# A change to a kernel

A Trainium2 kernel in raw Bass. Each change is traced through the code before it is run; then its result is given, and at the end why.

## The inputs

From the reference program:

~~~python
kernel_name = 'mk_xattn_ffn_d2_seqx_r4_8068d3'
~~~

The reference program's inputs, by name, type and shape:

~~~text
x: float32 [4, 512, 256]
ctx_1024: float32 [4, 512, 256]
mask_Bx1xSxS2_ik1: int32 [4, 1, 512, 512]
L0_xattn_wq: float32 [256, 256]
L0_xattn_bq: float32 [256]
L0_xattn_wk: float32 [256, 256]
L0_xattn_bk: float32 [256]
L0_xattn_wv: float32 [256, 256]
L0_xattn_bv: float32 [256]
L0_xattn_wo: float32 [256, 256]
L0_xattn_bo: float32 [256]
L0_xattn_pos_bias: float32 [512, 512]
L0_xattn_gamma: float32 [256]
L0_xattn_beta: float32 [256]
L0_xattn_w1: float32 [256, 1024]
L0_xattn_b1: float32 [1024]
L0_xattn_w2: float32 [1024, 256]
L0_xattn_b2: float32 [256]
L0_ffn_router_w: float32 [256, 64]
L0_ffn_router_b: float32 [64]
L0_ffn_w1: float32 [64, 256, 64]
L0_ffn_b1: float32 [64, 64]
L0_ffn_w2: float32 [64, 64, 256]
L0_ffn_b2: float32 [64, 256]
L0_ffn_sw1: float32 [2, 256, 512]
L0_ffn_sb1: float32 [2, 512]
L0_ffn_sw2: float32 [2, 512, 256]
L0_ffn_sb2: float32 [2, 256]
L1_xattn_Wq: float32 [256, 256]
L1_xattn_bq: float32 [256]
L1_xattn_Wk: float32 [256, 256]
L1_xattn_bk: float32 [256]
L1_xattn_Wv: float32 [256, 256]
L1_xattn_bv: float32 [256]
L1_xattn_Wo: float32 [256, 256]
L1_xattn_bo: float32 [256]
L1_ffn_w1: float32 [1024, 256]
L1_ffn_b1: float32 [1024]
L1_ffn_w2: float32 [256, 1024]
L1_ffn_b2: float32 [256]
~~~

## The kernel

This version passes the check below. Parts that the changes do not touch are left out, as marked.

~~~python
# ... lines 1 to 4 stand in the diff
FR = mybir.dt.float32r
BF16 = mybir.dt.bfloat16
I32 = mybir.dt.int32
ALU = mybir.AluOpType
ACT = mybir.ActivationFunctionType
AX = mybir.AxisListType
ds = bass.ds
P = 128
B, T, D, H = 4, 512, 256, 1024
C = D // P
NT = B * T // P
TT = T // P
HT = H // P
E, K_TOP, HE = 64, 8, 64
GR = E * HE // H
EG = E // GR
HEADS, HD = 16, 16
HPB = 4
BAND = 64
EPS = 1e-5
NEG = -(2.0 ** 100)
PASSES = ((0, 0), (1, 0), (0, 1))
class Shared:
    pass
class Chain:
    def __init__(self, eng, sem, start, per, passed=None):
        self.eng, self.sem, self.start, self.per, self.passed, self.k = eng, sem, start, per, passed, 0
    def inc(self, ins):
        self.k += 1
        ins.then_inc(self.sem, 1)
    def wait(self):
        self.eng.wait_ge(self.sem, self.start + self.k)
    def hold(self):
        self.wait()
        self.eng.sem_inc(self.passed, 1)
# ... lines 40 to 46 left out
class Norm:
    def __init__(self, sb, sem, name):
# ... lines 49 to 55 left out
        self.passed = sem("pool_passed")
# ... lines 57 to 62 left out
def norm_apply(dve, nm, n, chain, src, dst):
    dve.wait_ge(nm.root, n + 1)
    for tt in range(TT):
        chain.inc(dve.tensor_scalar(dst(tt), src(tt), nm.mv[:, tt, 0:1], nm.rstd[:, tt:tt + 1],
                                    ALU.subtract, ALU.mult))
def norm_scaled(dve, nm, n, chain, src, mid, gamma, shift, dst):
    dve.wait_ge(nm.root, n + 1)
    for tt in range(TT):
        chain.inc(dve.scalar_tensor_tensor(out=mid(tt), in0=src(tt), scalar=nm.mv[:, tt, 0:1], in1=gamma,
                                           op0=ALU.subtract, op1=ALU.mult))
    chain.wait()
    for tt in range(TT):
        chain.inc(dve.scalar_tensor_tensor(out=dst(tt), in0=mid(tt), scalar=nm.rstd[:, tt:tt + 1], in1=shift(tt),
                                           op0=ALU.mult, op1=ALU.add))
def norm_pool(pool, nm, n, power):
    pool.wait_ge(nm.stats, n * TT + TT)
    pool.sem_inc(nm.passed, 1)
# ... lines 80 to 89 left out
def turn_pe(pe, tn, n, src, ident):
    pe.wait_ge(tn.ready, n + 1)
    for c in range(C):
        pe.wait_ge(tn.lo, n * C + c + 1)
        for tt in range(TT):
            last = pe.transpose(tn.banks[c][:, tt * P:(tt + 1) * P], src(tt)[:, c * P:(c + 1) * P], ident)
        last.then_inc(tn.turned, 1)
def turn_act(act, tn, n, hi):
    for c in range(C):
        act.wait_ge(tn.turned, n * C + c + 1)
        act.activation(hi(c), tn.banks[c][:, :], ACT.Copy).then_inc(tn.hi, 1)
def turn_dve(dve, tn, n, hi, lo):
    for c in range(C):
        dve.wait_ge(tn.hi, n * C + c + 1)
        dve.tensor_tensor(lo(c), tn.banks[c][:, :], f(hi(c)), ALU.subtract).then_inc(tn.lo, 1)
def products(pe, out, lhs, rhs, chunks=C, passes=PASSES, start=True, stop=True, skip=False):
    n, m = 0, chunks * len(passes)
    for c in range(chunks):
        for a, b in passes:
            last = pe.matmul(out, lhs(a, c), rhs(b, c), start=start and n == 0, stop=stop and n == m - 1,
                             skip_group_check=skip)
            n += 1
    return last
RING = 4
LAG = 2
class Mlp:
    def __init__(self, sb, ps, sem, name, groups, gated=0):
        self.groups, self.gated = groups, gated
        self.hid = [ps(f"{name}_hid{i}", [P, T], F32) for i in range(2)]
        self.y = [ps(f"{name}_y{i}", [P, 2 * D], F32) for i in range(2)]
# ... lines 120 to 128 stand in the diff
        self.hi_gated = sem(name + "_hi_gated")
        self.hi_plain = sem(name + "_hi_plain")
        self.split = sem(name + "_split")
        self.h_used = sem(name + "_h_used")
        self.y_used = sem(name + "_y_used")
class Tile:
    def __init__(self, q, i, s, first=False):
        self.first = first
        self.q, self.i, self.t, self.n = q, i, s, q * B * HT + i * HT + s
        if s >= HT:
            self.i, self.t = i + 1, s - HT
def mlp_stream(eng, m, step, batch_end=None):
    for s in range(LAG):
        step(Tile(0, 0, s, s == 0), Tile(0, 0, s - 1) if s else None, None)
    def batch(q, i, peeled):
        def at(s):
            if not peeled or s < HT:
                return Tile(q, i, s)
            return Tile(q + 1, 0, s - HT, s == HT) if q + 1 < m.groups else None
        for s in range(LAG, HT + LAG):
            step(at(s), at(s - 1), at(s - LAG))
        if batch_end is not None:
            batch_end(q, i)
    for q in range(m.groups):
# ... lines 153 to 159 stand in the diff
            if new_group is not None and cur.first:
                new_group(cur.q)
            pe.wait_ge(m.activated, cur.n + 1)
# ... lines 163 to 171 stand in the diff
            if t == 0:
                pe.wait_ge(m.y_used, back.q * B + back.i + 1)
            for tt in range(TT):
                last = products(pe, m.y[tt // 2][:, (tt % 2) * D:(tt % 2 + 1) * D],
                                lambda a, c: m.h[a][:, t % RING, tt * P:(tt + 1) * P], lambda b, c: w2(b, t), chunks=1,
                                passes=p2, start=t == 0 and tt % 2 == 0, stop=t == HT - 1, skip=True)
            last.then_inc(m.h_used, 1)
    mlp_stream(pe, m, step)
def mlp_act(act, m, func, bias, scale=None):
    act.sem_inc(m.activated, 2)
    def step(cur, prev, _):
# ... lines 183 to 195 stand in the diff
def mlp_dve(dve, m, add_y):
# ... lines 197 to 203 stand in the diff
        if prev.q < m.gated:
            dve.wait_ge(m.hi_gated, prev.n + 1)
        else:
            dve.wait_ge(m.hi_plain, prev.n + 1 - m.gated * B * HT)
        dve.tensor_tensor(m.h[1][:, r, :], src, f(m.h[0][:, r, :]), ALU.subtract).then_inc(m.split, 1)
    def step(cur, prev, _):
        if prev is not None and prev.q >= m.gated:
            low(prev)
        if cur is not None:
# ... lines 213 to 221 stand in the diff
                dve.tensor_copy(m.h[0][:, r, :], m.hs[:, cur.t % 2, :]).then_inc(m.hi_plain, 1)
        if prev is not None and prev.q < m.gated:
            low(prev)
    def batch_end(q, i):
        dve.wait_ge(m.h_used, Tile(q, i, HT).n + RING)
        for j in range(2):
            last = add_y(q, i, j, m.y[j][:, :].rearrange("p (t d) -> p t d", d=D))
        last.then_inc(m.y_used, 1)
    mlp_stream(dve, m, step, batch_end)
COLS = {"bq0": C, "bk0": C, "bv0": C, "b1_0": HT, "rb": 1, "eb1": GR * HT, "sb1": HT, "bq1": C, "bk1": C,
        "b1_1": HT}
ROWS = ("bo0", "gamma", "beta", "b2_0", "sb2a", "sb2b", "bv1", "bo1", "b2_1")
def col_at(name, j=0):
    names = list(COLS)
    return sum(COLS[n] for n in names[:names.index(name)]) + j
def tile_of(buf, i):
    return lambda tt: buf[:, ds(i * TT + tt, 1), :].rearrange("p a d -> p (a d)")
def own(buf):
    return lambda tt: buf[:, tt, :]
def split_dma(sp, s, dst, srcs):
    for j, src in enumerate(srcs):
        sp.dma_start(dst[:, j], src.rearrange("(c p) n -> p c n", p=P)).then_inc(s, 16)
def build(nc, a, out):
    with ExitStack() as whole:
        def maker(stack):
            def sb(name, shape, dt):
                return stack.enter_context(nc.sbuf_tensor(name, shape, dt))
            def ps(name, shape, dt):
                return stack.enter_context(nc.psum_tensor(name, shape, dt))
            return sb, ps
# ... lines 252 to 259 stand in the diff
        g.x_res = sb("x_res", [P, NT, D], F32)
        g.xT = [sb(f"xT_{p}", [P, C, B * T], FR) for p in "hl"]
        g.ident = sb("ident", [P, P], F32)
        g.power = sb("power", [P, TT], F32)
        g.cols = sb("cols", [P, sum(COLS.values())], F32)
        g.rows = sb("rows", [P, len(ROWS), D], F32)
        g.w_stage = sb("w_stage", [P, 2, 2 * H], F32)
        g.consts = sem("constants_loaded")
        g.w_staged = sem("w_stage_loaded")
        g.w_split = sem("w_split")
        g.col = lambda name, j=0: g.cols[:, col_at(name, j):col_at(name, j) + 1]
        g.row = lambda name: g.rows[:, ROWS.index(name), :]
        g.xT_of = lambda i: (lambda q, c: g.xT[q][:, c, ds(i * T, T)])
        g.W1, g.W2 = [], []
        def group_buffers(stack, k):
            gsb, _ = maker(stack)
            g.W1.append([gsb(f"W1_{k}{p}", [P, C, H], FR) for p in "hl"])
            g.W2.append([gsb(f"W2_{k}{p}", [P, HT, D], FR) for p in "hl"])
# ... lines 278 to 289 stand in the diff
                    router_phase(nc, g, *maker(st2))
                with ExitStack() as st2:
                    moe_phase(nc, g, *maker(st2))
        with ExitStack() as st1:
            attention_phase(nc, g, *maker(st1))
        with ExitStack() as st1:
            sb1, ps1 = maker(st1)
            g.S1 = sb1("S1", [P, C, H], FR)
            g.S2 = sb1("S2", [P, HT, D], FR)
            g.alpha1 = sb1("alpha1", [P, HT], F32)
            g.alpha2 = sb1("alpha2", [P, D], F32)
            with ExitStack() as st2:
                binary_phase(nc, g, *maker(st2))
            ffn1_phase(nc, g, sb1, ps1)
def group_dma(sp, g, k):
    if k:
        sp.wait_ge(g.w_split, 4 * k)
    name1, name2, at = (("w1_0", "w2_0", 0) if k == 0 else ("ew1", "ew2", (k - 1) * H) if k <= GR
                        else ("sw1", "sw2", 0) if k == GR + 1 else ("w1_1", "w2_1", 0))
    sp.dma_start(g.w_stage[:, 0, :].rearrange("p (c n) -> p c n", c=C),
                 g.a[name1][:, at:at + H].rearrange("(c p) n -> p c n", p=P)).then_inc(g.w_staged, 16)
    sp.dma_start(g.w_stage[:, 1, :].rearrange("p (t n) -> p t n", t=HT),
                 g.a[name2][at:at + H, :].rearrange("(t p) n -> p t n", p=P)).then_inc(g.w_staged, 16)
def group_split(pool, g, k):
    pool.wait_ge(g.w_staged, 32 * (k + 1))
    for j, w in enumerate((g.W1, g.W2)):
        hi, lo = (w[k % 2][q][:, :, :].rearrange("p a b -> p (a b)") for q in range(2))
        pool.tensor_copy(hi, g.w_stage[:, j, :]).then_inc(g.w_split, 1)
        pool.wait_ge(g.w_split, 4 * k + 2 * j + 1)
        pool.tensor_tensor(lo, g.w_stage[:, j, :], f(hi), ALU.subtract).then_inc(g.w_split, 1)
def group_weights(g, k):
    return (lambda q, c, t: g.W1[k % 2][q][:, c, t * P:(t + 1) * P]), (lambda q, t: g.W2[k % 2][q][:, t, :])
def aft_phase(nc, g, sb, ps):
    a, sem = g.a, g.sem
# ... lines 324 to 326 left out
    W = [sb(f"aft_w{p}", [P, 4, C, D], FR) for p in "hl"]
    pos = sb("aft_pos", [P, TT, T], F32)
    npm = sb("aft_npm", [P, TT], F32)
    ewT = [sb(f"aft_ewT{p}", [P, TT, T], FR) for p in "hl"]
    emb = sb("aft_emb", [P, TT, D], F32)
    embT = [sb(f"aft_embT{p}", [P, C, T], FR) for p in "hl"]
# ... lines 333 to 335 left out
    ekT = [sb(f"aft_ekT{p}", [P, TT, D], FR) for p in "hl"]
    ekvT = [sb(f"aft_ekvT{p}", [P, TT, D], FR) for p in "hl"]
    y, yT = ekv, embT
    z = pos[:, :, :].rearrange("p a b -> p (a b)")[:, 0:TT * D].rearrange("p (t d) -> p t d", d=D)
    TP = [ps(f"aft_tp{i}", [P, T], F32) for i in range(2)]
    KB = [ps(f"aft_k{i}", [P, T], F32) for i in range(2)]
    VB = [ps(f"aft_v{i}", [P, T], F32) for i in range(2)]
    QB = [ps(f"aft_q{i}", [P, T], F32) for i in range(2)]
    nm, tn = Norm(sb, sem, "aft"), Turn(sem, "aft", TP)
    s_x, s_w, s_pos, s_ctx = (sem("aft_" + n) for n in ("x_loaded", "w_loaded", "pos_loaded", "ctx_loaded"))
# ... lines 346 to 348 left out
    s_c, s_pass = sem("aft_dve_chain"), sem("dve_passed")
# ... lines 350 to 356 left out
    def n_attn(i, last=False):
        return 2 * i + (1 if last else 2)
    with nc.Block() as block:
        @block.sync
        def _(sp):
# ... lines 362 to 365 left out
            sp.dma_start(g.ident[:, :], a["ident"]).then_inc(g.consts, 16)
            sp.dma_start(g.rows[:, :, :].rearrange("p r d -> p (r d)"),
                         a["rows"].rearrange("r d -> (r d)").partition_broadcast(P)).then_inc(g.consts, 16)
            sp.dma_start(g.x_res[:, TT:, :], x[:, TT:]).then_inc(s_rest, 16)
            sp.dma_start(g.attn[:, TT:, :], ctx[:, TT:]).then_inc(s_rest, 16)
            group_dma(sp, g, 0)
            group_dma(sp, g, 1)
        @block.scalar
        def _(act):
            act.dma_start(pos[:, :, :], a["pos"].rearrange("(t p) n -> p t n", p=P)).then_inc(s_pos, 16)
            for j, n in enumerate(("wq0", "wk0", "wv0", "wo0")):
                act.dma_start(wst[:, j], a[n].rearrange("(c p) n -> p c n", p=P)).then_inc(s_w, 16)
            act.wait_ge(s_w, 64)
            act.activation(W[0][:, :, :, :], wst, ACT.Copy).then_inc(s_wh, 1)
# ... lines 380 to 383 left out
            for jc in range(TT):
                act.wait_ge(s_ewt, jc + 1)
                act.activation(ewT[0][:, jc, :], QB[jc % 2][:, :], ACT.Copy).then_inc(s_ewh, 1)
# ... lines 387 to 394 left out
            def main(i):
                for src, dst, inn, done in ((KB, ekT, s["ekT"], s["ekTh"]), (VB, ekvT, s["ekvT"], s["ekvTh"])):
                    for j in range(2):
                        act.wait_ge(inn, 2 * i + j + 1)
                        act.activation(dst[0][:, 2 * j:2 * j + 2, :], src[j][:, :].rearrange("p (t d) -> p t d", d=D),
                                       ACT.Copy).then_inc(done, 1)
                for c in range(C):
                    act.wait_ge(s["y"], 2 * i + c + 1)
                    act.activation(yT[0][:, c, :], y[:, c, :], ACT.Copy).then_inc(s["yh"], 1)
            exponentials(0)
            with act.Fori(0, B - 1) as i:
# ... lines 406 to 408 left out
                turn_act(act, tn, n_attn(i), lambda c: g.xT_of(i)(0, c))
            main(B - 1)
            turn_act(act, tn, n_attn(B - 1, True), lambda c: g.xT_of(B - 1)(0, c))
        @block.gpsimd
        def _(pool):
# ... lines 414 to 423 left out
            with pool.Fori(0, B - 1) as i:
# ... lines 425 to 428 left out
        def _(dve):
            dve.sem_inc(tn.lo, C)
# ... lines 431 to 434 left out
            def emb_add(i, n, ch):
                ch.wait()
                dve.tensor_tensor(emb[:, :, :], emb[:, :, :], g.attn[:, ds(i * TT, TT), :], ALU.add)\
                   .then_inc(tn.ready, 1)
                dve.wait_ge(tn.ready, n + 1)
                dve.sem_inc(s_pass, 1)
# ... lines 441 to 452 left out
            def weighted(i):
                for c in range(C):
                    dve.wait_ge(s["v"], 2 * i + c + 1)
                    dve.wait_ge(s["ek"], 2 * i + c + 1)
                    dve.scalar_tensor_tensor(out=ekv[:, c, :], in0=VB[c][:, :], scalar=g.col("bv0", c),
                                             in1=ek[:, c, :], op0=ALU.add, op1=ALU.mult).then_inc(s["ekv"], 1)
            def main(i, ch, following):
# ... lines 460 to 467 left out
                for c in range(C):
                    dve.wait_ge(s["den"], 2 * i + c + 1)
                    ch.link(dve.scalar_tensor_tensor(out=sg[:, c, :], in0=sg[:, c, :], scalar=1.0, in1=TP[c][:, :],
                                                     op0=ALU.add, op1=ALU.mult))
                    ch.inc(dve.reciprocal(sg[:, c, :], sg[:, c, :]))
                ch.wait()
                for c in range(C):
                    dve.wait_ge(s["num"], 2 * i + c + 1)
                    dve.tensor_tensor(y[:, c, :], KB[c][:, :], sg[:, c, :], ALU.mult).then_inc(s["y"], 1)
# ... lines 477 to 481 left out
            def attention(i, ch):
                dve.wait_ge(s["attn"], i + 1)
                for j in range(2):
                    dve.tensor_tensor(z[:, 2 * j:2 * j + 2, :], QB[j][:, :].rearrange("p (t d) -> p t d", d=D),
                                      g.attn[:, ds(i * TT + 2 * j, 2), :], ALU.add).then_inc(s["z"], 1)
            def attention_norm(i, n, ch):
                dve.wait_ge(s["z"], 2 * i + 2)
                dve.sem_inc(s_pass, 1)
# ... lines 490 to 492 left out
                dve.sem_inc(tn.ready, 1)
                ch.inc(dve.tensor_copy(g.attn[:, ds(i * TT, TT), :], z))
            def turn_attention(i, n):
                turn_dve(dve, tn, n, lambda c: g.xT_of(i)(0, c), lambda c: g.xT_of(i)(1, c))
# ... lines 497 to 503 left out
            ch.inc(dve.tensor_scalar(nbq[:, :], g.cols[:, col_at("bq0"):col_at("bq0") + C], -1.0, None, ALU.mult))
# ... lines 505 to 517 left out
            with dve.Fori(0, B - 1) as i:
# ... lines 519 to 535 left out
        def _(pe):
            pe.wait_ge(g.consts, 48)
            turn_pe(pe, tn, 0, own(emb), g.ident[:, :])
            pe.wait_ge(s_ew, TT)
            for jc in range(TT):
                if jc >= 2:
                    pe.wait_ge(s_ewl, jc - 1)
                for tt in range(TT):
                    last = pe.transpose(QB[jc % 2][:, tt * P:(tt + 1) * P], pos[:, tt, jc * P:(jc + 1) * P],
                                        g.ident[:, :])
# ... lines 546 to 555 left out
            def turn_weights(i, src, banks, inn, done):
                pe.wait_ge(inn, 2 * i + 2)
                for jc in range(TT):
                    for c in range(C):
                        at = (jc % 2) * D + c * P
                        last = pe.transpose(banks[jc // 2][:, at:at + P], src[:, c, jc * P:(jc + 1) * P], g.ident[:, :])
# ... lines 562 to 582 left out
            with pe.Fori(0, B - 1) as i:
                main(i)
                turn_pe(pe, tn, n_emb(i + 1), own(emb), g.ident[:, :])
                project(i + 1, n_emb(i + 1), lambda: pe.wait_ge(s["z"], 2 * i + 2))
                turn_ek(i + 1)
                turn_pe(pe, tn, n_attn(i), own(z), g.ident[:, :])
                turn_ekv(i + 1)
            main(B - 1)
            turn_pe(pe, tn, n_attn(B - 1, True), own(z), g.ident[:, :])
def tiles(row, n=2):
    return row.unsqueeze(1).to_broadcast([P, n, D])
def ffn0_phase(nc, g, sb, ps):
    m = Mlp(sb, ps, g.sem, "ffn0", 1)
    s_b2, s_beta = g.sem("ffn0_b2_added"), g.sem("ffn0_beta_added")
    with nc.Block() as block:
        @block.sync
        def _(sp):
            group_dma(sp, g, 2)
# ... lines 601 to 603 left out
            pool.tensor_tensor(g.x_res[:, :, :], g.x_res[:, :, :], tiles(g.row("beta"), NT), ALU.add).then_inc(s_beta, 1)
            group_split(pool, g, 1)
            pool.wait_ge(s_beta, 1)
        @block.tensor
        def _(pe):
            pe.wait_ge(g.w_split, 4)
            mlp_pe(pe, m, lambda q: group_weights(g, 0), g.xT_of)
        @block.scalar
        def _(act):
            mlp_act(act, m, ACT.Relu, lambda tile: g.col("b1_0", tile.t))
        @block.vector
        def _(dve):
            def add_y(q, i, j, y):
                dst = g.attn[:, ds(i * TT + 2 * j, 2), :]
                dve.wait_ge(s_b2, 1)
                return dve.tensor_tensor(dst, y, dst, ALU.add)
            mlp_dve(dve, m, add_y)
def router_phase(nc, g, sb, ps):
    a, sem = g.a, g.sem
    xn = sb("rt_xn", [P, TT, D], F32)
    rws = sb("rt_rws", [P, C, P], F32)
    RW = [sb(f"rt_rw{p}", [P, C, P], FR) for p in "hl"]
    b2s = sb("rt_b2s", [P, D], F32)
    B2 = [sb(f"rt_b2{p}", [P, D], FR) for p in "hl"]
    lgT = sb("rt_lgT", [P, T], F32)
    lg = sb("rt_lg", [P, TT, E], F32)
    left = sb("rt_left", [P, TT, E], F32)
    top = sb("rt_top", [P, TT, K_TOP], F32)
    ntop = sb("rt_ntop", [P, TT], F32)
    ex = sb("rt_ex", [P, TT, E], F32)
# ... lines 634 to 646 stand in the diff
    with nc.Block() as block:
        @block.sync
# ... lines 649 to 655 stand in the diff
            def roots(i):
                norm_pool(pool, nm, 2 * i, g.power)
                norm_pool(pool, nm, 2 * i + 1, g.power)
            def add_sb2(i):
                pool.wait_ge(tn.ready, i + 1)
                pool.sem_inc(nm.passed, 1)
                x_b = g.x_res[:, ds(i * TT, TT), :]
                pool.tensor_tensor(x_b, x_b, tiles(sb2[:, :], TT), ALU.add).then_inc(s_sb2, 1)
            roots(0)
            pool.wait_ge(s_sum, 1)
            with pool.Fori(0, B - 1) as i:
                add_sb2(i)
                roots(i + 1)
# ... lines 669 to 676 stand in the diff
                turn_act(act, tn, i, lambda c: g.xT_of(i)(0, c))
                act.wait_ge(s["lg"], i + 1)
                act.activation(lgT[:, :], LG[:, :], ACT.Identity, bias=g.col("rb")).then_inc(s["lgT"], 1)
# ... lines 680 to 688 stand in the diff
            def x_new(i, ch):
                norm_scaled(dve, nm, 2 * i, ch, tile_of(g.attn, i), own(xn), g.row("gamma"), tile_of(g.x_res, i),
                            tile_of(g.x_res, i))
            def x_stats(i, ch):
                ch.hold()
                norm_stats(dve, nm, ch, tile_of(g.x_res, i))
            def x_norm(i, ch):
                norm_apply(dve, nm, 2 * i + 1, ch, tile_of(g.x_res, i), own(xn))
                ch.wait()
                dve.sem_inc(tn.ready, 1)
            ch = Chain(dve, s_c, 0, PRE, s_pass)
            norm_stats(dve, nm, ch, tile_of(g.attn, 0))
            x_new(0, ch)
            x_stats(0, ch)
            x_norm(0, ch)
            ch.end()
            dve.wait_ge(s_wh, 2)
            dve.tensor_tensor(RW[1][:, :, :], rws[:, :, :], f(RW[0][:, :, :]), ALU.subtract).then_inc(s_wl, 1)
            dve.tensor_tensor(B2[1][:, :], b2s[:, :], f(B2[0][:, :]), ALU.subtract).then_inc(s_wl, 1)
            def batch(i, ch, following):
                turn_dve(dve, tn, i, lambda c: g.xT_of(i)(0, c), lambda c: g.xT_of(i)(1, c))
                if following:
                    norm_stats(dve, nm, ch, tile_of(g.attn, i + 1))
                    x_new(i + 1, ch)
                dve.wait_ge(s["lt"], i + 1)
                ch.inc(dve.tensor_copy(lg[:, :, :], LT[:, :].rearrange("p (t e) -> p t e", t=TT)[:, :, 0:E]))
                ch.hold()
                for tt in range(TT):
                    ch.inc(dve.max(top[:, tt, :], lg[:, tt, :]))
                ch.wait()
                dve.tensor_scalar(ntop[:, :], top[:, :, 0], -1.0, None, ALU.mult).then_inc(s["ntop"], 1)
                for tt in range(TT):
                    ch.inc(dve.match_replace(left[:, tt, :], top[:, tt, :], lg[:, tt, :], -3e38))
                ch.wait()
                ch.link(dve.tensor_tensor(left[:, :, :], lg[:, :, :], left[:, :, :], ALU.not_equal))
                dve.wait_ge(s["ex"], TT * i + TT)
                ch.link(dve.tensor_tensor(ex[:, :, :], ex[:, :, :], left[:, :, :], ALU.mult))
                ch.link(dve.tensor_reduce(tot[:, :], ex[:, :, :], AX.X, ALU.add))
                ch.link(dve.reciprocal(tot[:, :], tot[:, :]))
                for tt in range(TT):
                    ch.inc(dve.tensor_scalar(ex[:, tt, :], ex[:, tt, :], tot[:, tt:tt + 1], None, ALU.mult))
                ch.wait()
                cw = ex[:, :, :].rearrange("p t (g e) -> p t g e", g=GR)
                ch.link(dve.tensor_copy(cwx[:, :, :, 0, :], cw))
                dve.tensor_tensor(cwx[:, :, :, 1, :], cw, f(cwx[:, :, :, 0, :]), ALU.subtract).then_inc(s["cwx"], 1)
                if following:
                    x_stats(i + 1, ch)
                    x_norm(i + 1, ch)
                dve.wait_ge(s_sb2, i + 1)
                dve.wait_ge(s["yb"], i + 1)
                for j in range(2):
                    dst = g.x_res[:, ds(i * TT + 2 * j, 2), :]
                    ch.inc(dve.tensor_tensor(dst, YB[j][:, :].rearrange("p (t d) -> p t d", d=D), dst, ALU.add))
                ch.wait()
                ch.end()
            with dve.Fori(0, B - 1) as i:
                batch(i, Chain(dve, s_c, PRE + i * PER, PER, s_pass), True)
            batch(B - 1, Chain(dve, s_c, PRE + (B - 1) * PER, LAST, s_pass), False)
        @block.tensor
        def _(pe):
            pe.wait_ge(s_wl, 2)
            with pe.Fori(0, B) as i:
                turn_pe(pe, tn, i, own(xn), g.ident[:, :])
                pe.wait_ge(tn.lo, C * i + 2 * C)
                products(pe, LG[:, :], lambda q, c: RW[q][:, c, :], g.xT_of(i)).then_inc(s["lg"], 1)
                pe.wait_ge(s["lgT"], i + 1)
                for tt in range(TT):
# ... lines 756 to 767 stand in the diff
                                         B2[q][:, :], start=tt % 2 == 0 and q == 0, stop=q == 1, skip_group_check=True)
                last.then_inc(s["yb"], 1)
# ... lines 770 to 782 stand in the diff
                if k > 2:
                    pool.wait_ge(m.h_used, RING + (k - 2) * B * HT)
                group_split(pool, g, k)
        @block.tensor
# ... lines 787 to 806 stand in the diff
            mlp_dve(dve, m, add_y)
class NormTurn:
    def __init__(self, g, sb, name, xn, banks):
        self.g, self.xn = g, xn
        self.nm, self.tn = Norm(sb, g.sem, name), Turn(g.sem, name, banks)
        self.s_c, self.s_pass = g.sem(name + "_norm_chain"), g.sem("dve_passed")
    def pool(self, pool):
        with pool.Fori(0, B) as i:
            norm_pool(pool, self.nm, i, self.g.power)
    def act(self, act, mid, before=B - 1):
        for first, last in ((0, before), (before, B)):
            with act.Fori(first, last) as i:
                turn_act(act, self.tn, i, lambda c: self.g.xT_of(i)(0, c))
            if last == before:
                mid()
    def dve(self, dve, mid):
        g, nm, tn = self.g, self.nm, self.tn
        def apply(i, ch):
            norm_apply(dve, nm, i, ch, tile_of(g.x_res, i), own(self.xn))
            ch.wait()
            dve.sem_inc(tn.ready, 1)
        def turn(i):
            turn_dve(dve, tn, i, lambda c: g.xT_of(i)(0, c), lambda c: g.xT_of(i)(1, c))
        dve.sem_inc(tn.lo, C)
        ch = Chain(dve, self.s_c, 0, 2 * TT, self.s_pass)
        norm_stats(dve, nm, ch, tile_of(g.x_res, 0))
        apply(0, ch)
        with dve.Fori(0, B - 1) as i:
            ch = Chain(dve, self.s_c, (i + 1) * 2 * TT, 2 * TT, self.s_pass)
            norm_stats(dve, nm, ch, tile_of(g.x_res, i + 1))
# ... lines 837 to 841 left out
    def pe(self, pe, mid=lambda: None):
        with pe.Fori(0, B - 1) as i:
            turn_pe(pe, self.tn, i, own(self.xn), self.g.ident[:, :])
        mid()
        turn_pe(pe, self.tn, B - 1, own(self.xn), self.g.ident[:, :])
def attention_phase(nc, g, sb, ps):
    a, sem = g.a, g.sem
    WP = [sb(f"at_w{p}", [P, 3, C, D], FR) for p in "hl"]
    WO = [sb(f"at_wo{p}", [P, HPB, D], FR) for p in "hl"]
    SELK = sb("at_selk", [P, HPB, 2, P], FR)
    SELQ = sb("at_selq", [P, 2 * HPB, 2, P], FR)
    cT = [sb(f"at_cT{p}", [P, C, T], FR) for p in "hl"]
    kT = [sb(f"at_kT{p}", [P, C, T], FR) for p in "hl"]
    qT = kT
    KST = sb("at_kst", [P, HEADS // 2, T], FR)
    QST = sb("at_qst", [P, 2, T], FR)
    VAUG = sb("at_vaug", [P, TT, HEADS, P], FR)
    PTS = [sb(f"at_pt{p}", [P, 2, T], FR) for p in "hl"]
# ... lines 860 to 875 left out
    PT = [ps(f"at_tp{i}", [P, T], F32) for i in range(2)]
    OB = ps("at_o", [P, T], F32)
    QB = ps("at_qb", [P, T], F32)
    SB = [ps(f"at_s{i}", [P, T], F32) for i in range(TT)]
    MB, NB = SB, len(SB)
    nt = NormTurn(g, sb, "at", vS, PT)
    s_w, s_sel, s_ws, s_wh, s_wl = (sem("at_" + n) for n in ("w_loaded", "sel_loaded", "sel_split", "w_hi", "w_lo"))
    s_pass = sem("dve_passed")
# ... lines 884 to 897 left out
    with nc.Block() as block:
        @block.sync
        def _(sp):
            def load_ctx(i):
                sp.dma_start(cst, a["ctxT"][:, ds(i * T, T)].rearrange("(c p) t -> p c t", p=P)).then_inc(s["ctx"], 16)
            load_ctx(0)
            for j, n in enumerate(("wq1", "wk1", "wv1")):
                sp.dma_start(wst[:, j], a[n].rearrange("(c p) n -> p c n", p=P)).then_inc(s_w, 16)
            sp.dma_start(wost, a["wo1"].rearrange("(g p) n -> p g n", p=P)).then_inc(s_w, 16)
            sp.dma_start(selst, a["sel_qk"]).then_inc(s_sel, 16)
            with sp.Fori(0, B) as i:
                for j in range(2):
                    sp.wait_ge(s["mk"], 2 * i + j + 1)
                    sp.dma_start(mst[:, :, :], a["mask"][ds(i * T + j * 2 * P, 2 * P), :]
# ... lines 912 to 915 left out
        def _(pool):
            nt.pool(pool)
            pool.memset(f(VAUG[:, :, :, :]), 0.0).then_inc(s_z, 1)
            pool.sem_inc(s["v"], 1)
            pool.wait_ge(g.consts, 48)
            pool.tensor_scalar(nid[:, :], g.ident[:, :], NEG, 1.0, ALU.mult, ALU.mult).then_inc(s_nid, 1)
            vh = vS.rearrange("p t (h d) -> p t h d", d=HD)
            pool.wait_ge(s_z, 1)
            with pool.Fori(0, B) as i:
                emptied(pool, i, 3)
                pool.sem_inc(sem("pool_passed"), 1)
# ... lines 927 to 935 left out
        def _(act):
            def split_weights():
                act.wait_ge(s["ctx"], 16)
                act.activation(cT[0][:, :, :], cst, ACT.Copy).then_inc(s["cTh"], 1)
                act.wait_ge(s_w, 64)
                act.activation(WP[0][:, :, :, :], wst, ACT.Copy).then_inc(s_wh, 1)
                act.activation(WO[0][:, :, :], wost, ACT.Copy).then_inc(s_wh, 1)
            nt.act(act, split_weights)
            act.wait_ge(s_sel, 16)
            act.activation(SELK[:, :, :, :].rearrange("p a b m -> p (a b m)"), selst[:, 0:NK], ACT.Copy).then_inc(s_ws, 1)
            act.activation(SELQ[:, :, :, :].rearrange("p a b m -> p (a b m)"), selst[:, NK:], ACT.Copy).then_inc(s_ws, 1)
            act.sem_inc(s["p"], TT)
            act.sem_inc(s["qst"], 2)
            act.wait_ge(s_ws, 2)
            with act.Fori(0, B) as i:
# ... lines 951 to 955 left out
                for p in range(1, HEADS // 2, 2):
                    act.wait_ge(s["mb"], SLOTS * i + 4 + p + 1)
                    act.activation(KST[:, p, :], MB[(4 + p) % NB][:, :], ACT.Copy).then_inc(s["kst"], 1)
                project(1, qT, "bq1", 12)
                def stack(h):
                    act.wait_ge(s["qs"], HEADS * i + h + 1)
                    act.activation(QST[:, h % 2, :], QB[:, :], ACT.Copy).then_inc(s["qst"], 1)
                stack(0)
                for m in range(NP + TT):
# ... lines 965 to 971 left out
                    if m >= TT:
# ... lines 973 to 975 left out
                        act.activation(PTS[0][:, j % 2, :], PT[j % 2][:, :], ACT.Copy).then_inc(s["pth"], 1)
                    if j == 0 and h + 1 < HEADS:
                        stack(h + 1)
                    if m == NP:
                        act.wait_ge(s["ctx"], 16 * i + 32)
                        act.activation(cT[0][:, :, :], cst, ACT.Copy).then_inc(s["cTh"], 1)
                for q in range(HPB):
                    act.wait_ge(s["on"], HPB * i + q + 1)
                    act.activation(ON[0][:, q, :], OS[:, q, :], ACT.Copy).then_inc(s["onh"], 1)
        @block.vector
        def _(dve):
            def split_weights():
                dve.wait_ge(s["cTh"], 1)
                dve.sem_inc(s["cTl"], 1)
# ... lines 990 to 994 left out
            dve.sem_inc(s["mk"], 1)
            dve.sem_inc(s["mbf"], NB)
            dve.sem_inc(s["ptl"], 2)
            dve.sem_inc(s["os"], 1)
            with dve.Fori(0, B) as i:
# ... lines 1000 to 1024 left out
                def scale(q):
                    dve.wait_ge(s["mb"], SLOTS * i + 14 + q + 1)
                    dve.wait_ge(s["os"], HPB * i + q + 2)
                    ch.link(dve.tensor_tensor(OS[:, q, :], OS[:, q, :], MB[(14 + q) % NB][:, :], ALU.mult))
                    dve.sem_inc(s["mbf"], 1)
                    dve.sem_inc(s["on"], 1)
                for m in range(NP + TT + 1):
# ... lines 1032 to 1046 left out
                    if m == NP + 1:
                        dve.tensor_copy(RDR.rearrange("p t (h r) -> p (t h) r", r=2 * HD),
                                        den[:, :, :].rearrange("p t h -> p (t h)").unsqueeze(2).to_broadcast(
# ... lines 1050 to 1064 left out
                for j in range(2):
                    dve.wait_ge(s["mb"], SLOTS * i + 18 + j + 1)
                    dst = g.x_res[:, ds(i * TT + 2 * j, 2), :]
                    ch.link(dve.tensor_tensor(dst, MB[(18 + j) % NB][:, :].rearrange("p (t d) -> p t d", d=D), dst, ALU.add))
                    dve.sem_inc(s["mbf"], 1)
                ch.end()
        @block.tensor
        def _(pe):
# ... lines 1073 to 1075 left out
            pe.sem_inc(s["pv"], 2)
            pe.sem_inc(s["pt"], 5)
            with pe.Fori(0, B) as i:
# ... lines 1079 to 1104 left out
                project(0, g.xT_of(i))
# ... lines 1106 to 1132 left out
                def spread(q):
                    bk = bank()
                    for t in range(TT):
                        last = pe.transpose(bk[:, t * P:(t + 1) * P], RDR[:, t, q * P:(q + 1) * P], g.ident[:, :])
# ... lines 1137 to 1140 left out
                for m in range(NP + TT + 2):
# ... lines 1142 to 1148 left out
                    if TT <= m < NP + TT:
# ... lines 1150 to 1152 left out
                        for t in range(TT):
                            last = pe.transpose(PT[j % 2][:, t * P:(t + 1) * P],
                                                PR[:, (h - 1) % 2, t, j * P:(j + 1) * P], g.ident[:, :])
# ... lines 1156 to 1172 left out
def binary_phase(nc, g, sb, ps):
    a, sem = g.a, g.sem
# ... lines 1175 to 1178 left out
    TP = [ps(f"bi_tp{i}", [P, T], F32) for i in range(2)]
    A1, A2 = ps("bi_a1", [P, HT, 2], F32), ps("bi_a2", [P, D], F32)
# ... lines 1181 to 1184 left out
    with nc.Block() as block:
        @block.sync
        def _(sp):
            sp.dma_start(g.w_stage[:, 0, :].rearrange("p (c n) -> p c n", c=C),
                         a["w1_1"].rearrange("(c p) n -> p c n", p=P)).then_inc(s_l, 16)
            sp.dma_start(g.w_stage[:, 1, :].rearrange("p (t n) -> p t n", t=HT),
# ... lines 1191 to 1202 left out
        def _(dve):
# ... lines 1204 to 1214 left out
            dve.tensor_scalar(g.alpha1[:, :], A1[:, :, 0], 1.0 / D, None, ALU.mult).then_inc(s_al, 1)
            dve.tensor_scalar(g.alpha2[:, :], A2[:, :], 1.0 / H, None, ALU.mult).then_inc(s_al, 1)
        @block.tensor
        def _(pe):
            def sums1():
                pe.wait_ge(s_m, 2)
                pe.wait_ge(s_o, 1)
                for t in range(HT):
# ... lines 1223 to 1228 left out
            for t in range(HT):
                last = pe.matmul(A2[:, :], ones[:, :], mag[:, 1, t * D:(t + 1) * D], start=t == 0, stop=t == HT - 1)
            last.then_inc(s_a, 1)
def ffn1_phase(nc, g, sb, ps):
    m = Mlp(sb, ps, g.sem, "ffn1", 1)
# ... lines 1234 to 1237 left out
    with nc.Block() as block:
        @block.sync
        def _(sp):
            with sp.Fori(0, B) as i:
                sp.wait_ge(m.y_used, i + 2)
                sp.dma_start(o[:, ds(i * TT, TT), :], g.x_res[:, ds(i * TT, TT), :]).then_inc(s_out, 16)
            sp.wait_ge(s_out, 16 * B)
        @block.tensor
        def _(pe):
            weights = (lambda q, c, t: g.S1[:, c, t * P:(t + 1) * P]), (lambda q, t: g.S2[:, t, :])
            mlp_pe(pe, m, lambda q: weights, g.xT_of, p1=((0, 0), (0, 1)), p2=((0, 0), (1, 0)))
# ... lines 1249 to 1253 left out
        def _(dve):
            chains = {}
            def add_y(q, i, j, y):
# ... lines 1257 to 1259 left out
                dst = g.x_res[:, ds(i * TT + 2 * j, 2), :]
                ch.link(dve.tensor_tensor(fin[:, j], y, tiles(g.alpha2[:, :]), ALU.mult))
# ... lines 1262 to 1269 left out
def gate_selector():
    import numpy as np
    row = np.arange(P)
    expert = (row // (2 * EG)) * EG + row % EG
    return (expert[:, None] == np.arange(E)[None, :]).astype(np.float32)
def stack_selectors():
    import numpy as np
# ... lines 1277 to 1286 left out
def kernel(**inputs):
    import numpy as np
    import concourse.bacc as bacc
    from concourse.bass_utils import run_bass_kernel_spmd as run
# ... lines 1291 to 1303 left out
    arrays = {
# ... lines 1305 to 1307 left out
        "rows": cc(np.stack([row[n] for n in ROWS])), "ident": np.eye(P, dtype=np.float32),
# ... lines 1309 to 1312 left out
        "eb2": cc(np.broadcast_to(eb2.reshape(GR, 1, EG, D), (GR, 2, EG, D)).reshape(P, D)),
        "ew1": cc(v["L0_ffn_w1"].transpose(1, 0, 2).reshape(D, E * HE)), "ew2": v["L0_ffn_w2"].reshape(E * HE, D),
        "sw1": cc(v["L0_ffn_sw1"].transpose(1, 0, 2).reshape(D, H)), "sw2": v["L0_ffn_sw2"].reshape(H, D),
        "sel_gate": gate_selector(), "sel_qk": stack_selectors(),
# ... lines 1317 to 1322 left out
    for n, x in arrays.items():
        ins["in_" + n] = cc(x)
        aps[n] = nc.dram_tensor("in_" + n, x.shape, mybir.dt.from_np(x.dtype), kind="ExternalInput").ap()
    out = nc.dram_tensor("out", (B * T, D), F32, kind="ExternalOutput").ap()
# ... lines 1327 to 1329 left out
~~~

## The check

Each version is built for the chip and then run in the instruction-level simulator with its race detector on. The run must end, and the outputs must be finite and agree with the reference within bounds. A version can fail by a data race, a semaphore race, a deadlock, NaN or inf, wrong values, a read of memory that it has not written, or a refusal by the build. The simulator fills memory that was never written with NaN and refuses most reads of bytes that still belong to an earlier tile.

## Change 1, to the kernel above

~~~diff
--- before.py
+++ after.py
@@ -1,4 +1,4 @@
-from contextlib import ExitStack
+from contextlib import ExitStack, contextmanager
 import concourse.bass as bass
 from concourse import mybir
 F32 = mybir.dt.float32
@@ -120,9 +120,9 @@
         self.hs = sb(name + "_hs", [P, 2, T], F32)
         self.h = [sb(f"{name}_h{'hl'[i]}", [P, RING, T], FR) for i in range(2)]
         if gated:
-            self.gate = [ps(f"{name}_gate{i}", [P, T], F32) for i in range(2)]
+            self.gate = sb(name + "_gate", [P, RING, T], F32)
             self.ms = sb(name + "_ms", [P, RING, T], F32)
-            self.gate_ready = sem(name + "_gate_ready")
+            self.gate_loaded = [sem(f"{name}_gate_loaded{i}") for i in range(RING)]
             self.gate_used = sem(name + "_gated")
         self.hid_ready = sem(name + "_hid_ready")
         self.activated = sem(name + "_activated")
@@ -153,7 +153,7 @@
         with eng.Fori(0, B - 1) as i:
             batch(q, i, False)
         batch(q, B - 1, True)
-def mlp_pe(pe, m, weights, xt, gate=None, new_group=None, p1=PASSES, p2=PASSES):
+def mlp_pe(pe, m, weights, xt, new_group=None, p1=PASSES, p2=PASSES):
     pe.sem_inc(m.h_used, RING)
     def step(cur, _, back):
         if cur is not None:
@@ -163,9 +163,6 @@
             x = xt(cur.i)
             w1 = weights(cur.q)[0]
             products(pe, m.hid[cur.t % 2][:, :], lambda a, c: w1(a, c, cur.t), x, passes=p1).then_inc(m.hid_ready, 1)
-            if cur.q < m.gated:
-                pe.wait_ge(m.gate_used, cur.n + 1)
-                pe.matmul(m.gate[cur.t % 2][:, :], *gate(cur), start=True, stop=True).then_inc(m.gate_ready, 1)
         if back is not None:
             t, w2 = back.t, weights(back.q)[1]
             pe.wait_ge(m.split, back.n + 1 + RING)
@@ -183,13 +180,13 @@
         if cur is not None:
             act.wait_ge(m.hid_ready, cur.n + 1)
             if cur.q < m.gated:
-                act.wait_ge(m.gate_used, cur.n + 1)
+                act.wait_ge(m.gate_used, cur.n + RING - 1)
             else:
                 act.wait_ge(m.split, cur.n + RING - 1)
             act.activation(m.hs[:, cur.t % 2, :], m.hid[cur.t % 2][:, :], func, bias=bias(cur),
                            scale=1.0 if scale is None else scale(cur)).then_inc(m.activated, 1)
         if prev is not None and prev.q < m.gated:
-            act.wait_ge(m.gate_used, prev.n + 3)
+            act.wait_ge(m.gate_used, prev.n + RING + 1)
             act.wait_ge(m.h_used, prev.n + 1)
             act.activation(m.h[0][:, prev.t % RING, :], m.ms[:, prev.t % RING, :], ACT.Copy).then_inc(m.hi_gated, 1)
     mlp_stream(act, m, step)
@@ -197,7 +194,7 @@
     dve.sem_inc(m.split, RING)
     dve.sem_inc(m.y_used, 1)
     if m.gated:
-        dve.sem_inc(m.gate_used, 2)
+        dve.sem_inc(m.gate_used, RING)
     def low(prev):
         r = prev.t % RING
         src = m.ms[:, r, :] if prev.q < m.gated else m.hs[:, prev.t % 2, :]
@@ -213,9 +210,9 @@
             r = cur.t % RING
             dve.wait_ge(m.activated, cur.n + 3)
             if cur.q < m.gated:
-                dve.wait_ge(m.gate_ready, cur.n + 1)
+                dve.wait_ge(m.gate_loaded[r], 32 * (cur.q * B * HT // RING + cur.i * HT // RING + cur.t // RING + 1))
                 dve.wait_ge(m.split, cur.n + 1)
-                dve.tensor_tensor(m.ms[:, r, :], m.hs[:, cur.t % 2, :], m.gate[cur.t % 2][:, :], ALU.mult)\
+                dve.tensor_tensor(m.ms[:, r, :], m.hs[:, cur.t % 2, :], m.gate[:, r, :], ALU.mult)\
                    .then_inc(m.gate_used, 1)
             else:
                 dve.wait_ge(m.h_used, cur.n + 1)
@@ -252,8 +249,16 @@
         sems = {}
         def sem(name):
             if name not in sems:
-                sems[name] = whole.enter_context(nc.semaphore(name))
+                sems[name] = nc.alloc_semaphore(name=name)
             return sems[name]
+        @contextmanager
+        def own_semaphores():
+            kept, before = dict(sems), nc.snapshot_sems()
+            yield
+            nc.clear_and_free_semaphores(nc.allocated_since(before))
+            nc.all_engine_barrier()
+            sems.clear()
+            sems.update(kept)
         g = Shared()
         g.a, g.out, g.sem = a, out, sem
         sb, _ = maker(whole)
@@ -278,12 +283,12 @@
         with ExitStack() as st:
             group_buffers(st, 0)
             g.attn = maker(st)[0]("attn", [P, NT, D], F32)
-            with ExitStack() as st1:
+            sem("pool_passed"), sem("dve_passed")
+            with ExitStack() as st1, own_semaphores():
                 aft_phase(nc, g, *maker(st1))
             with ExitStack() as st1:
                 group_buffers(st1, 1)
-                g.cwT = maker(st1)[0]("cwT", [P, B * T], FR)
-                g.gate_sel = maker(st1)[0]("gate_sel", [P, E], F32)
+                g.cw = nc.dram_tensor("expert_weights", (E, B * T), F32).ap()
                 with ExitStack() as st2:
                     ffn0_phase(nc, g, *maker(st2))
                 with ExitStack() as st2:
@@ -634,13 +639,15 @@
     tot = sb("rt_tot", [P, TT], F32)
     cwx = sb("rt_cwx", [P, TT, GR, 2, EG], FR)
     cwTs = sb("rt_cwTs", [P, T], FR)
+    cwo = sb("rt_cwo", [P, B, 2, P], F32)
     TP = [ps(f"rt_tp{i}", [P, T], F32) for i in range(2)]
-    LG, LT, CT = (ps("rt_" + n, [P, T], F32) for n in ("lgp", "ltp", "ctp"))
+    LG, LT, CT, EB = (ps("rt_" + n, [P, T], F32) for n in ("lgp", "ltp", "ctp", "ebp"))
     YB = [ps(f"rt_yb{i}", [P, 2 * D], F32) for i in range(2)]
     nm, tn = Norm(sb, sem, "rt"), Turn(sem, "rt", TP)
     s_w, s_wh, s_wl, s_c = (sem("rt_" + n) for n in ("w_loaded", "w_hi", "w_lo", "dve_chain"))
     s_pass = sem("dve_passed")
-    s = {n: sem("rt_s_" + n) for n in ("lg", "lgT", "lt", "ntop", "ex", "cwx", "ct", "cwTs", "yb")}
+    s = {n: sem("rt_s_" + n) for n in ("lg", "lgT", "lt", "ntop", "ex", "cwx", "ct", "cwTs", "yb", "et", "cwo")}
+    s_cw = sem("rt_cw_stored")
     sb2 = sb("rt_sb2", [P, D], F32)
     s_sum, s_sb2 = sem("rt_sb2_summed"), sem("rt_sb2_added")
     PRE, PER, LAST = 20, 40, 20
@@ -649,7 +656,13 @@
         def _(sp):
             sp.dma_start(rws[:, :, :], a["rw"].rearrange("(c p) n -> p c n", p=P)).then_inc(s_w, 16)
             sp.dma_start(b2s[:, :], a["eb2"]).then_inc(s_w, 16)
-            sp.dma_start(g.gate_sel[:, :], a["sel_gate"]).then_inc(s_w, 16)
+            with sp.Fori(0, B) as i:
+                sp.wait_ge(s["cwo"], i + 1)
+                for x in range(2):
+                    sp.dma_start(g.cw[:, ds(i * T, T)].rearrange("e (j x p) -> e j x p", j=2, x=2)[:, :, x, :],
+                                 cwo[E * x:E * x + E, ds(i, 1), :, :].rearrange("e o j p -> e (o j) p"))\
+                        .then_inc(s_cw, 16)
+            sp.wait_ge(s_cw, 32 * B)
         @block.gpsimd
         def _(pool):
             pool.tensor_tensor(sb2[:, :], g.row("sb2a"), g.row("sb2b"), ALU.add).then_inc(s_sum, 1)
@@ -669,8 +682,7 @@
             add_sb2(B - 1)
         @block.scalar
         def _(act):
-            act.sem_inc(s["cwTs"], 1)
-            act.wait_ge(s_w, 48)
+            act.wait_ge(s_w, 32)
             act.activation(RW[0][:, :, :], rws[:, :, :], ACT.Copy).then_inc(s_wh, 1)
             act.activation(B2[0][:, :], b2s[:, :], ACT.Copy).then_inc(s_wh, 1)
             with act.Fori(0, B) as i:
@@ -680,9 +692,11 @@
                 act.wait_ge(s["ntop"], i + 1)
                 for tt in range(TT):
                     act.activation(ex[:, tt, :], lg[:, tt, :], ACT.Exp, bias=ntop[:, tt:tt + 1]).then_inc(s["ex"], 1)
+                act.wait_ge(s["et"], i + 1)
+                act.activation(cwo[:, ds(i, 1), :, :].rearrange("p o j n -> p (o j n)"), EB[:, 0:2 * P], ACT.Copy)\
+                   .then_inc(s["cwo"], 1)
                 act.wait_ge(s["ct"], i + 1)
                 act.activation(cwTs[:, :], CT[:, :], ACT.Copy).then_inc(s["cwTs"], 1)
-                act.activation(g.cwT[:, ds(i * T, T)], CT[:, :], ACT.Copy).then_inc(s["cwTs"], 1)
         @block.vector
         def _(dve):
             dve.sem_inc(tn.lo, C)
@@ -756,12 +770,15 @@
                     last = pe.transpose(LT[:, tt * P:(tt + 1) * P], lgT[:, tt * P:(tt + 1) * P], g.ident[:, :])
                 last.then_inc(s["lt"], 1)
                 pe.wait_ge(s["cwx"], i + 1)
-                pe.wait_ge(s["cwTs"], 2 * i + 1)
+                for j in range(2):
+                    last = pe.transpose(EB[:, j * P:(j + 1) * P],
+                                        ex[:, 2 * j:2 * j + 2, :].rearrange("p t e -> p (t e)"), g.ident[:, :])
+                last.then_inc(s["et"], 1)
                 for tt in range(TT):
                     last = pe.transpose(CT[:, tt * P:(tt + 1) * P],
                                         f(cwx[:, tt, :, :, :].rearrange("p g q e -> p (g q e)")), g.ident[:, :])
                 last.then_inc(s["ct"], 1)
-                pe.wait_ge(s["cwTs"], 2 * i + 2)
+                pe.wait_ge(s["cwTs"], i + 1)
                 for tt in range(TT):
                     for q in range(2):
                         last = pe.matmul(YB[tt // 2][:, (tt % 2) * D:(tt % 2 + 1) * D], cwTs[:, tt * P:(tt + 1) * P],
@@ -770,13 +787,18 @@
 def moe_phase(nc, g, sb, ps):
     a, sem = g.a, g.sem
     m = Mlp(sb, ps, sem, "moe", GR + 1, gated=GR)
-    SEL = sb("moe_sel", [P, GR * HT, P], FR)
-    s_selr = sem("moe_sel_ready")
     with nc.Block() as block:
         @block.sync
         def _(sp):
-            for k in range(3, GR + 2):
-                group_dma(sp, g, k)
+            for q in range(GR):
+                group_dma(sp, g, q + 3) if q + 3 < GR + 2 else None
+                with sp.Fori(0, B) as i:
+                    for t in range(HT):
+                        sp.wait_ge(m.gate_used, q * B * HT + i * HT + t + 1)
+                        e = q * EG + 2 * t
+                        for x in range(2):
+                            sp.dma_start(m.gate[HE * x:HE * x + HE, t % RING, :],
+                                         g.cw[e + x, ds(i * T, T)].partition_broadcast(HE)).then_inc(m.gate_loaded[t % RING], 16)
         @block.gpsimd
         def _(pool):
             for k in range(2, GR + 2):
@@ -787,20 +809,13 @@
         def _(pe):
             def new_group(q):
                 pe.wait_ge(g.w_split, 4 * (q + 2))
-                if q < GR:
-                    pe.wait_ge(s_selr, q + 1)
-            mlp_pe(pe, m, lambda q: group_weights(g, q + 1), g.xT_of,
-                   gate=lambda tile: (SEL[:, tile.q * HT + tile.t, :], g.cwT[:, ds(tile.i * T, T)]),
-                   new_group=new_group)
+            mlp_pe(pe, m, lambda q: group_weights(g, q + 1), g.xT_of, new_group=new_group)
         @block.scalar
         def _(act):
             mlp_act(act, m, ACT.Silu,
                     lambda tile: g.col("eb1", tile.q * HT + tile.t) if tile.q < GR else g.col("sb1", tile.t))
         @block.vector
         def _(dve):
-            for q in range(GR):
-                dve.tensor_copy(SEL[:, q * HT:(q + 1) * HT, :].rearrange("p t m -> p (t m)").rearrange("p (e m) -> p e m", m=HE),
-                                g.gate_sel[:, q * EG:(q + 1) * EG].unsqueeze(2).to_broadcast([P, EG, HE])).then_inc(s_selr, 1)
             def add_y(q, i, j, y):
                 dst = g.x_res[:, ds(i * TT + 2 * j, 2), :]
                 return dve.tensor_tensor(dst, y, dst, ALU.add)
~~~

### Trace

1. Hunks in order.
- The imports gain `contextmanager`.
- `Mlp`: `gate` moves from two PSUM banks to SBUF `[P, RING, T]`. `gate_ready` becomes four semaphores `gate_loaded[0..3]`.
- `mlp_pe`: the gate matmul and its waits go.
- `mlp_act`: the `gate_used` thresholds become `cur.n + RING - 1` and `prev.n + RING + 1`.
- `mlp_dve`: the initial `gate_used` is RING, the wait is on `gate_loaded[r]`, and the product reads SBUF.
- `build`: semaphores come from `alloc_semaphore`. `own_semaphores` clears those of the first phase. `cwT` and `gate_sel` go, and DRAM `g.cw` appears.
- Router: new `cwo`, bank `EB`, semaphores `et`, `cwo`, `s_cw`, and stores from sync. The `s_w` wait is 32 and the `cwTs` counts halve.
- MoE: `SEL` and `s_selr` go. Sync interleaves `group_dma` with gate loads.

2. Sizes. T = 512, HT = 8, GR = 64*64/1024 = 4, EG = 16, B = 4, so a group has B*HT = 32 tiles. Router PSUM is TP 2, LG, LT, CT, EB 4, YB 2, which is 8 banks of 2 KiB and exactly fills a partition. In SBUF the router gains `cwo`, 4*2*128*4 = 4 KiB, and loses `cwT`, 8 KiB. MoE gains 8 KiB of `gate` and loses 16 KiB of `SEL` and 8 KiB of `cwT`. Space closes.

3. Semaphore clearing. Is a semaphore shared with later phases cleared? `sem("pool_passed"), sem("dve_passed")` stands before the snapshot, and `consts`, `w_staged`, `w_split` are made earlier still in `build`. Those survive. The phase's own names are removed from `sems` by `sems.update(kept)` after the clear. Whether every DMA of the first phase is waited for lies partly in omitted lines (the waits on `s_rest`). The printed lines show no fault.

4. Router store. Who writes `cwo` before sync reads it? The activation `cwo[:, ds(i, 1), :, :] ... EB[:, 0:2 * P]` increments `cwo`, and sync waits `s["cwo"] >= i + 1`. Transpose j puts (t, e) on partitions, so partition 64x + e holds token tile 2j + x. The store writes column j*256 + x*128 + p of row e, which matches. Each batch has its own `cwo` slice, so nothing is overwritten. `sp.wait_ge(s_cw, 32 * B)` waits for 8 DMAs * 16 = 128, the full count that the Trainium skill's DMA page requires before data is taken as landed.

5. Does anything overwrite EB or ex too early? PE's transpose into EB for i+1 follows `cwx >= i + 2`, whose chain needs `ex` of i+1 from ACT, and ACT issues those exponentials after its EB copy of batch i. ACT overwrites `ex` for i+1 only after its own wait on `et >= i + 1`. The CT reuse is ordered by the `cwTs >= i + 1` wait before PE goes on. These are closed.

6. Gate slots. Sync waits `gate_used >= n + 1`, where the value is 4 plus the products done. Tile 0 passes at 4, and tile 4 needs 5, so product 0 must be done. Slot n % 4 is then free. ACT's `n + 3` means product n-2 is done, which frees `hs` slot n % 2. `prev.n + 5` means product prev is done. The two halves of one tile share `gate_loaded[r]`, and DVE waits for both: 32 for tile 0, 64 for tile 4. The next pair on that semaphore is issued only after product n, so increments from different tiles cannot mix. The last gated tile 127 waits 32*(24+6+1+1) = 1024, matching 32 loads per slot.

7. Values. Partition p of tile t belongs to expert 2t + p // 64. Sync uses `e = q * EG + 2 * t` and x of 0 or 1, up to 15 within the group, at partitions 64x. The mapping agrees.

8. Now the order on the sync queue: `group_dma(sp, g, q + 3)` precedes the loads of group q. Can that wait depend on those loads? For q = 0, k = 3 and `sp.wait_ge(g.w_split, 4 * k)` needs 12. Pool splits k = 2 with no `h_used` wait, since `if k > 2` is false, and its staging was issued in an earlier phase, `ffn0_phase`. 12 is reached, and sync goes on through the loads of tiles 0 to 31.

9. For q = 1 sync calls `group_dma(sp, g, 4)`, which waits `w_split >= 16`. The count is 12 after group 2, and 16 needs group_split(3). Pool first executes `pool.wait_ge(m.h_used, RING + (k - 2) * B * HT)` with k = 3, that is 4 + 32 = 36. `h_used` starts at 4 and PE adds one for each second-layer tile, so 36 needs tile 31's second product.

10. What does PE need for tile 31? `pe.wait_ge(m.split, back.n + 1 + RING)` is `split >= 36`. DVE starts `split` at 4 and adds one in each `low`, so 36 needs `low(31)`. Where does DVE issue `low(31)`? `batch(0, 3)` is peeled. At s = 8, `at(8)` is `Tile(1, 0, 0, True)` with n = 32, and `at(7)` is tile 31. In `step` a gated `prev` is handled after the `cur` block: `if prev is not None and prev.q < m.gated: low(prev)` stands last. So DVE must first pass tile 32's wait.

11. Tile 32's wait: r = 0, q = 1, i = 0, t = 0, giving `gate_loaded[0] >= 32 * (8 + 0 + 0 + 1) = 288`. Group 0 supplied 8 pairs, 8*32 = 256. The ninth pair is issued by sync only after `group_dma(4)`, which is held at step 9. Does any other queue load the gate? No: only the sync block increments `gate_loaded`.

12. The cycle: sync waits on w_split 16 from Pool. Pool waits on h_used 36 while it stands at 35. PE waits on split 36 while it stands at 35. DVE waits on gate_loaded[0] 288 while it stands at 256. That load is behind sync's own wait. No timing can break it, because each engine's stream is in program order. Before the change, sync issued only the weight DMAs, and nothing DVE needed stood behind them.

13. Remaining places. `cur.i * HT // RING` uses a division on a loop value; whether the builder takes it is not shown, and the Trainium skill does not say. `g.cw` is an internal DRAM tensor whose store completes before the MoE block. The product with both inputs in SBUF starts at partition 0 for both, so the mismatched-quadrant hazard on the Trainium skill's VectorE page is not met.

14. Weighing. The router stores, the slot ring and the address mapping hold. The cross-group cycle at tile 32 of the MoE phase is certain on every schedule and precedes any output. The only rival is a build refusal from step 13 or from the new semaphore calls, which nothing printed supports. The forecast is a hang.

Verdict before the run: it deadlocks (chance of passing: 3 in 100).

### Result

The version deadlocked.

~~~text
DeadlockException: Deadlock detected!
simulate(): machine quiescent with 29 timeline(s) still parked — deadlock:
  core 0 I-2296: parked on SemWait { wait: SyncWait { sync_type: semaphore, id: 102, ant_name: Some("w_split"), wait_mode: sem_ge_imm, wait_value: Some(16), wait_reg: None }, receive_overhead_ns: 0 }
  core 0 I-2656: parked on SemWait { wait: SyncWait { sync_type: semaphore, id: 149, ant_name: Some("moe_h_used"), wait_mode: sem_ge_imm, wait_value: Some(36), wait_reg: None }, receive_overhead_ns: 8 }
  core 0 I-3071: parked on SemWait { wait: SyncWait { sync_type: semaphore, id: 148, ant_name: Some("moe_split"), wait_mode: sem_ge_imm, wait_value: Some(36), wait_reg: None }, receive_overhead_ns: 29 }
  core 0 I-4759: parked on SemWait { wait: SyncWait { sync_type: semaphore, id: 143, ant_name: Some("moe_gated"), wait_mode: sem_ge_imm, wait_value: Some(37), wait_reg: None }, receive_overhead_ns: 4 }
  core 0 I-5387: parked on SemWait { wait: SyncWait
~~~

## Trying a fix

Steps 8 to 12 found this cycle. The printed waits match: sync on `w_split` 16, Pool on `moe_h_used` 36, PE on `moe_split` 36, ACT on `moe_gated` 37 for `prev` tile 32. The fifth entry is cut. Tile 32's gate load must precede `group_dma` 4.

~~~diff
--- before.py
+++ after.py
@@ -792,5 +792,4 @@
         def _(sp):
             for q in range(GR):
-                group_dma(sp, g, q + 3) if q + 3 < GR + 2 else None
                 with sp.Fori(0, B) as i:
                     for t in range(HT):
@@ -800,4 +799,6 @@
                             sp.dma_start(m.gate[HE * x:HE * x + HE, t % RING, :],
                                          g.cw[e + x, ds(i * T, T)].partition_broadcast(HE)).then_inc(m.gate_loaded[t % RING], 16)
+                if q + 3 < GR + 2:
+                    group_dma(sp, g, q + 3)
         @block.gpsimd
         def _(pool):
~~~

Groups 3, 4 and 5 are staged after gate groups 0, 1 and 2. Their waits 12, 16 and 20 need `h_used` of nothing, 36 and 68, so gate tiles 32 and 64 suffice, both already issued. Group 5's split needs 100, hence tile 96, loaded after staging 5 is issued. Counts and buffers stay unchanged. The remaining risk is a later fault in the MoE tail or the phases behind it that the deadlock hid. Chance of passing: 88 in 100.

The patched version passed the check.

The pass confirms, in the simulator (not run on a chip), that issuing the next gates first breaks the cycle. The patch cures the fault but orders more than is needed: group 4's staging, possible once tile 32 is gated, tile 31's second product is done and group 3 is split, now waits behind all of group 1's gate loads, the last asking for `gate_used` 64. "Must precede" in the cause holds for one shared queue with DVE's order as printed, tile 32's product before `low(31)`; weight staging on Pool's queue, each `group_dma` after the split that it waits for, would leave the gates free. No other printed place needs mending.

## Why change 1 failed

The rule comes from the code: each queue takes its waits in program order, so a load that a wait depends on cannot stand behind that wait on the same queue. The same semaphore waits would stop a chip too; not run there. The passing kernel before the change had the `group_dma` loop alone on sync and made the gate on PE, so no gate stood behind it.

The trace in hindsight. The forecast of the trace was right. Steps 9 to 12 decided it and hold when recounted. The message confirms the waits of sync, Pool and PE; DVE's wait lies beyond the printed part and rests on the code. The patched version keeps the `//` index and the new semaphore calls, so step 13's doubt about the builder is settled for this check. Step 3 names the wrong line for one detail: `sems.clear()` removes the phase's names, and `sems.update(kept)` puts the kept ones back. Its conclusion stands. Step 3 rested partly on left-out lines, the waits on `s_rest`; the pass of the patched version, with the same clearing, shows no fault in the simulator.

To carry over. When loads that feed a software pipeline are put on a queue that also carries waits for the weight ring, trace the first tile of the next group: check that its load does not stand behind a wait needing the last tile of the present group, where the consumer handles the new tile before finishing the old one.
